# A change to a kernel

A Trainium2 kernel in raw Bass. Each change is traced through the code before it is run; then its result is given, and at the end why.

## The inputs

From the reference program:

~~~python
kernel_name = 'mk_gnn_preln_d2_gnn_r8_21e7b8'
~~~

The reference program's inputs, by name, type and shape:

~~~text
x: float32 [12500, 256]
src: int32 [200000]
dst: int32 [200000]
edge_weight: float32 [200000]
edge_weight1: float32 [200000, 1]
L0_gnn_weight: float32 [256, 256]
L1_gnn_Wq: float32 [256, 256]
L1_gnn_bq: float32 [256]
L1_gnn_Wk: float32 [256, 256]
L1_gnn_bk: float32 [256]
L1_gnn_Wv: float32 [256, 256]
L1_gnn_bv: float32 [256]
L1_gnn_Wo: float32 [256, 256]
L1_gnn_bo: float32 [256]
~~~

## The kernel

This version passes the check below. Parts that the changes do not touch are left out, as marked.

~~~python
from contextlib import ExitStack
import numpy as np
import concourse.bass as bass
from concourse import mybir
P = 128
N = 12500
E = 200000
D = 256
NH = 8
NB = 98
NLAST = N - (NB - 1) * P
T = 1563
J = T + NB - 1
# ... lines 14 to 25 stand in the diff
AX = mybir.AxisListType
class Engine:
    def __init__(self, sem):
        self.sem = sem
        self.count = 0
        self.todo = []
        self.seen = {}
    def waits(self, tokens):
        for t in tokens:
            if t is None:
                continue
            sem, value = t
            if self.seen.get(id(sem), 0) < value:
                self.seen[id(sem)] = value
                self.todo.append(lambda e, sem=sem, value=value: e.wait_ge(sem, value))
    def op(self, fn, *tokens):
        self.waits(tokens)
        self.count += 1
        sem = self.sem
        self.todo.append(lambda e: fn(e).then_inc(sem, 1))
        return (sem, self.count)
    def do(self, fn, *tokens):
        self.waits(tokens)
        self.todo.append(fn)
class Slot:
# ... lines 51 to 53 left out
    def dma(self, eng, fn, *tokens):
        eng.waits(tokens)
        self.count += 16
        sem = self.sem
        eng.todo.append(lambda e: fn(e).then_inc(sem, 16))
# ... lines 59 to 62 left out
def build(nc, x, src, dst, edge_weight, weight, Wq, bq, Wk, bk, Wv, bv, Wo, bo, out, dump=None):
    def dram(name, shape, dt=F32):
        return nc.dram_tensor(name, shape, dt, kind="Internal").ap()
    fields = dram("fields", (JP, 5 * P))
    starts = dram("starts", (JP, P))
    dvec = dram("dvec", (8, JP))
    ivec = dram("ivec", (8, JP), I32)
# ... lines 70 to 75 left out
    kvt = dram("kvt", (NB * P, KVW))
    qt = dram("qt", (NB * P, D))
    x1t = dram("x1t", (NB * P, D))
    with ExitStack() as top:
        top.enter_context(nc.allow_non_contiguous_dma(reason="vectors of one element per partition"))
        def mksem(name):
            return top.enter_context(nc.semaphore(name))
        def sb(stack, name, shape, dt=F32):
            return stack.enter_context(nc.sbuf_tensor(name, shape, dt))
        psum = [top.enter_context(nc.psum_tensor(f"ps{i}", [P, 512], F32)) for i in range(8)]
# ... lines 86 to 95 left out
        def phase(name, program, slots, kept=always):
            with ExitStack() as stack:
                eng = {k: Engine(mksem(f"{name}_{k}")) for k in ("pe", "dve", "act", "pool", "sp")}
                slot = {}
                used = [0, 0]
                for k, n in slots.items():
                    q = k in by_pool
                    while len(kept[q]) < used[q] + n:
                        kept[q].append(Slot(mksem(f"{name}_dma{int(q)}_{len(kept[q])}")))
                    slot[k] = kept[q][used[q]:used[q] + n]
                    used[q] += n
                program(stack, eng, slot)
                block = stack.enter_context(nc.Block())
                for key, deco in (("pe", block.tensor), ("dve", block.vector), ("act", block.scalar),
                                  ("pool", block.gpsimd), ("sp", block.sync)):
                    def run(e, todo=eng[key].todo):
                        for fn in todo:
                            fn(e)
                    deco(run)
        def four(kept, e, name):
            if "regs" not in kept:
                kept["regs"] = [e.alloc_register(f"{name}{i}") for i in range(4)]
            return kept["regs"]
        def bcast(ap, n):
            return ap.rearrange("p (a b) -> p a b", a=1).to_broadcast([P, n, ap.shape[-1]])
# ... lines 121 to 127 left out
        def histogram(stack, en, keyT, ready, name, more=None):
            pe, dve = en["pe"], en["dve"]
            hot = sb(stack, f"hot{name}", [P, 3, W, P], BF16)
            C = sb(stack, f"C{name}", [P, JP])
# ... lines 132 to 148 left out
            scan = None
            for k in range(4):
                n = min(512, T - 512 * k)
                first = scan is None
                scan = dve.op(lambda e, k=k, n=n, first=first: e.tensor_tensor_scan(
# ... lines 154 to 169 left out
        def ranks(stack, en, keyT, ready, name):
            dve = en["dve"]
            C, _, _, t_C = histogram(stack, en, keyT, ready, name)
# ... lines 173 to 180 left out
            def one(t):
# ... lines 182 to 184 left out
            def two(t):
# ... lines 186 to 226 left out
        def start(stack, en, sl):
# ... lines 228 to 232 left out
            ds = sb(stack, "ds", [P, 1])
# ... lines 234 to 236 left out
            t1 = dve.op(lambda e: e.tensor_scalar(ident[:, :], inti[:, :], 0.0, None, ALU.is_equal), a)
# ... lines 238 to 258 left out
            sp.waits([c.token for c in sl["cp"]])
        phase("start", start, {"cp": 3, "ld": 3})
        def sort_pass(k):
            def program(stack, en, sl):
# ... lines 263 to 300 left out
                done = [s.token for s in sl["sc"]]
# ... lines 302 to 313 left out
                sp.waits(done)
# ... lines 315 to 318 left out
        def prep(stack, en, sl):
# ... lines 320 to 380 left out
            for q in (pe, dve, act, pool, sp):
                q.waits([dt, t_fields, prev[0], prev[1]])
            first.close()
            crow = sb(stack, "crow", [P, 13, P])
            def stats():
# ... lines 386 to 391 left out
                for b in range(NB):
                    act.op(lambda e, b=b: e.activation(h[:, b, :], h[:, b, :], ACT.Relu, bias=sc[:, 2, b:b + 1],
                                                       scale=sc[:, 1, b:b + 1]), (dve.sem, dve.count))
# ... lines 395 to 405 left out
            sp.waits([dt, gen.token])
# ... lines 407 to 414 left out
        def l0a(stack, en, sl):
# ... lines 416 to 418 left out
            NT = 20
# ... lines 420 to 426 left out
            with ExitStack() as pre:
                tidx = sb(pre, "tidx", [P, 13], I32)
                bbc = sb(pre, "bbc", [P, JP])
                dl = sb(pre, "dl0", [P, JP])
                si = sb(pre, "si", [P, JP], I32)
                fg = sb(pre, "fg", [P, 2, 5 * P])
# ... lines 433 to 436 left out
                fgfree = [None] * 2
                psfree = [None] * 4
# ... lines 439 to 462 left out
                b4 = dve.op(lambda e: e.tensor_copy(si[:, :], sT[:, :]), psfree[2])
                b4 = dve.op(lambda e: e.tensor_scalar(si[:, :], si[:, :], 7, None, ALU.logical_shift_right), b4)
                b5 = dve.op(lambda e: e.tensor_copy(sdig[:, :], si[:, :]), b4)
            for q in (pe, dve, act, pool, sp):
                q.waits([b3, b5, *psfree, *fgfree, g])
            Ob = sb(stack, "Ob0", [P, 2, W, P], BF16)
            Os = sb(stack, "Os0", [P, 2, W, P], BF16)
            OT = sb(stack, "OT0", [P, NT, P])
# ... lines 471 to 482 left out
            tb = gen.dma(sp, lambda e: e.dma_start(basebc[:, :], bvec.to_broadcast([P, P])), g)
# ... lines 484 to 492 left out
            obtok, ostok, otok, hetok, hedone, rktok, scaled, ranked = ({} for _ in range(8))
# ... lines 494 to 497 left out
            def onehots(w):
                n = min(W, J - w * W)
                j0 = w * W
                obtok[w] = dve.op(lambda e: e.tensor_tensor(
                    Ob[:, w % 2, 0:n, :], bcast(iotab[:, :], n), rows_of(dloc[:, j0:j0 + n]), ALU.is_equal),
                    otok.get((j0 - W) // 4 - 1))
                ostok[w] = dve.op(lambda e: e.tensor_tensor(
                    Os[:, w % 2, 0:n, :], bcast(iotab[:, :], n), rows_of(sdig[:, j0:j0 + n]), ALU.is_equal),
                    ranked.get(j0 - W - 1))
            def columns(j):
                if j >= J:
                    return
                psb = psum[0][:, :].bitcast(BF16)
                w = j // W
                for i in range(4):
                    t = pe.op(lambda e, i=i: e.transpose(psb[:, i * P:(i + 1) * P], Ob[:, w % 2, j % W + i, :],
                                                         identb[:, :]), obtok[w], bank[0])
                bank[0] = otok[j // 4] = act.op(lambda e: e.copy(
                    OT[:, j % NT:j % NT + 4, :], psb[:, 0:4 * P].rearrange("p (j n) -> p j n", n=P)), t,
                    hedone.get(j - NT + 3))
            def products(j):
                if j % 4 == 0:
                    m = min(4, J - j)
                    def ld(e):
                        r = four(vals, e, "l0a")
                        e.load(r[:m], brow[0:1, j:j + m])
                        vals["v"] = [e.snap(x, min_val=0, max_val=NB - 1) for x in r[:m]]
# ... lines 525 to 532 left out
            def weigh(j):
                k = 1 + j % 3
                scaled[j] = bank[k] = act.op(lambda e: e.activation(mt[:, j % NM, 0:D], psum[k][:, 0:D], ACT.Copy,
                                                                    scale=wT[:, j:j + 1]),
# ... lines 537 to 541 left out
                if j % W == W - 1 or j == J - 1:
                    w = j // W
                    n = j % W + 1
                    j0 = w * W
# ... lines 546 to 565 left out
            pool.waits(mfree)
            sp.waits([dt, t_z])
        phase("l0a", l0a, {"gen": 1, "gen2": 1, "fg": 2, "cg": 2, "ms": 3 * W})
        hstack.close()
        def l0b(stack, en, sl):
            pe, dve, act, pool, sp = (en[k] for k in ("pe", "dve", "act", "pool", "sp"))
            (gen,) = sl["gen"]
            acc = sb(stack, "acc0", [P, NB, D])
# ... lines 574 to 590 left out
            O = sb(part, "O1", [P, 2, W, P])
# ... lines 592 to 611 left out
            ofree = [None] * 2
            vs, vd = {}, {}
            mtok, otok, ptok = {}, {}, {}
            S = {"acc": None}
            sp.waits([g])
            dve.waits([az, k])
            def load(w):
                for j in range(w * W, min(J, (w + 1) * W)):
                    if j % 4 == 0:
                        n = min(4, J - j)
                        def lds(e, j=j, n=n):
                            r = four(vs, e, "l0s")
                            e.load(r[:n], rows[0:1, 0, j:j + n])
                            vs["v"] = [e.snap(x, min_val=0, max_val=T - 1) for x in r[:n]]
                        sp.do(lds)
                    mtok[j] = sl["m"][j % NM].dma(sp, lambda e, j=j: e.dma_start(
                        mt[:, j % NM, :], msgs[bass.ds(vs["v"][j % 4] * P, P), :]), mfree[j % NM])
            def onehots(w):
                if w >= NW:
                    return
                j0 = w * W
                n = min(W, J - j0)
                s0 = j0 % NM
                a = dve.op(lambda e: e.tensor_tensor(sl8[:, w % 2, 0:n], mt[:, s0:s0 + n, D], bbc[:, j0:j0 + n],
                                                     ALU.subtract), *[mtok[j] for j in range(j0, j0 + n)])
                otok[w] = dve.op(lambda e: e.tensor_tensor(
                    O[:, w % 2, 0:n, :], bcast(iota[:, :], n), rows_of(sl8[:, w % 2, 0:n]), ALU.is_equal),
                    a, ofree[w % 2])
# ... lines 640 to 646 left out
            def add(j):
                if j % 4 == 0:
                    n = min(4, J - j)
                    def ld(e):
                        r = four(vd, e, "l0d")
                        e.load(r[:n], rows[0:1, 1, j:j + n])
                        vd["v"] = [e.snap(x, min_val=0, max_val=NB - 1) for x in r[:n]]
                    dve.do(ld)
                def fn(e):
                    t = acc[:, bass.ds(vd["v"][j % 4], 1), :].rearrange("p a b -> p (a b)")
                    return e.tensor_tensor(t, t, psum[j % 4][:, 0:D], ALU.add)
                S["acc"] = bank[j % 4] = dve.op(fn, ptok.pop(j), S["acc"])
# ... lines 659 to 669 left out
            for q in (pe, dve, act, pool, sp):
                q.waits([last, t_w, bt, *t_wt, *mfree])
# ... lines 672 to 687 left out
            def x_product(b):
                for f in range(2):
                    m[b] = pe.op(lambda e, f=f: e.matmul(psum[b % 4][:, 0:D], lhsT=acc[:, b, f * P:(f + 1) * P],
                                                         rhs=wts[:, f, :], start=(f == 0), stop=(f == 1)), bank[b % 4])
            def x_add(b):
                a[b] = bank[b % 4] = xfree[b % NX] = dve.op(lambda e: e.tensor_tensor(
                    acc[:, b, :], xt[:, b % NX, :], psum[b % 4][:, 0:D], ALU.add), m[b], l[b])
            def x_stats(b):
                sfree[b % 4] = dve.op(lambda e: e.bn_stats(stt[:, b % 4, :], acc[:, b, :]), a[b], sfree[b % 4])
                sl["st"][b % 4].dma(sp, lambda e: e.dma_start(x1t[b * P:(b + 1) * P, :], acc[:, b, :]), a[b],
# ... lines 698 to 700 left out
            pipeline([x_load, lambda b: None, lambda b: None, x_product, x_add, x_stats, x_aggr], NB)
            nrm = norm_all(dve, act, mv, sc, epst, *sfree, t_eps)
            NY = 3
# ... lines 704 to 706 left out
            kvo = sb(stack, "kvo", [P, NY, KVW])
# ... lines 708 to 712 left out
            ofree = [None] * NY
            def h_norm(b):
                s = b % NY
                hd[b] = act.op(lambda e: e.activation(ht[:, s, :], acc[:, b, :], ACT.Relu, bias=sc[:, 2, b:b + 1],
                                                      scale=sc[:, 1, b:b + 1]), nrm, hfree[s])
            def h_turn(b):
# ... lines 719 to 724 left out
                cp[b] = bank[k] = act.op(lambda e: e.copy(hT[:, b % NY, :], psum[k][:, 0:D]), tr[b], hTfree[b % NY])
# ... lines 726 to 737 left out
            def h_out(b):
                s = b % NY
                k, k2 = 2 + b % 2, 4 + b % 3
                a1 = bank[k] = dve.op(lambda e: e.tensor_tensor(qo[:, s, :], psum[k][:, 0:D], bias[:, 0, :], ALU.add),
                                      qm[b], ofree[s])
                dve.op(lambda e: e.tensor_tensor(kvo[:, s, 0:D], psum[k2][:, 0:D], bias[:, 1, :], ALU.add),
                       km[b], t_one)
                a3 = bank[k2] = dve.op(lambda e: e.tensor_tensor(
                    kvo[:, s, D:KVW].rearrange("p (h d) -> p h d", h=NH)[:, :, 0:32],
                    psum[k2][:, D:2 * D].rearrange("p (h d) -> p h d", h=NH),
                    bias[:, 2, :].rearrange("p (h d) -> p h d", h=NH), ALU.add))
                o = sl["qo"][s]
                o.dma(sp, lambda e: e.dma_start(qt[b * P:(b + 1) * P, :], qo[:, s, :]), a1)
                ofree[s] = o.dma(sp, lambda e: e.dma_start(kvt[b * P:(b + 1) * P, :], kvo[:, s, :]), a3)
            pipeline([h_norm, h_turn, h_products, h_out], NB)
            sp.waits(ofree + [q.token for q in sl["st"]])
        phase("l0b", l0b, {"gen": 1, "m": 3 * W, "w": 3, "x": 6, "st": 4, "qo": 3})
        def l1(stack, en, sl):
            pe, dve, act, pool, sp = (en[k] for k in ("pe", "dve", "act", "pool", "sp"))
            (gen,) = sl["gen"]
            acc = sb(stack, "acc2", [P, NB, NH, 33])
# ... lines 759 to 771 stand in the diff
                tidx = sb(pre, "tidx2", [P, 13], I32)
                same = sb(pre, "same", [P, JP + 1])
                tmp = sb(pre, "tmpI", [P, JP], I32)
                dl = sb(pre, "dl", [P, JP])
                fg = sb(pre, "fg2", [P, 2, 5 * P])
                g = gen.dma(sp, lambda e: e.dma_start(tidx[:, :], ivec[0:1, :].rearrange("a (c p) -> p (a c)", p=P)))
                g = gen.dma(sp, lambda e: e.dma_start(same[:, 1:JP + 1], dvec[3:4, :].to_broadcast([P, JP])))
                fgfree = [None] * 2
                psfree = [None] * 2
                for c in range(13):
                    s = c % 2
                    lf = sl["fg"][s].dma(pool, lambda e, c=c, s=s: e.indirect_dma_start(
                        fg[:, s, :], None, fields, bass.IndirectOffsetOnAxis(ap=tidx[:, c:c + 1], axis=0)),
                        g, fgfree[s])
                    for i, (dstt, k) in enumerate(((dl, 1), (sI, 0), (FT, 3), (LT, 4))):
                        a = pe.op(lambda e, i=i, s=s, k=k: e.transpose(psum[i % 2][:, 0:P],
                                                                       fg[:, s, k * P:(k + 1) * P], ident[:, :]),
                                  lf, psfree[i % 2])
# ... lines 790 to 798 stand in the diff
                    fgfree[s] = a
                a = dve.op(lambda e: e.scalar_tensor_tensor(
                    out=dloc[:, :], in0=same[:, 1:JP + 1], scalar=-float(P), in1=dl[:, :], op0=ALU.mult,
                    op1=ALU.add), psfree[0], psfree[1], g)
                m = dve.op(lambda e: e.memset(same[:, 0:1], -1.0), g)
                t = dve.op(lambda e: e.tensor_copy(tmp[:, :], same[:, 1:JP + 1]), g)
                r0 = dve.op(lambda e: e.tensor_copy(irow[0:1, :], tmp[0:1, :]), t)
# ... lines 806 to 822 stand in the diff
            PM = sb(stack, "PM", [64, P])
            PL = sb(stack, "PL", [P, W, 9])
            absent = sb(stack, "absent", [P, W])
            val = sb(stack, "val", [P, NH, W])
            D0 = sb(stack, "D0", [P, 2, NH, W])
# ... lines 828 to 837 stand in the diff
            dve.waits([az])
            kvfree = [None] * NK
            ofree = [None] * NOF
# ... lines 841 to 848 stand in the diff
            S = {"carry": t_carry, "d0": t_d0}
            def onehots(w):
                n = min(W, J - w * W)
                j0 = w * W
                obtok[w] = dve.op(lambda e: e.tensor_tensor(
                    Ob[:, w % 2, 0:n, :], bcast(iotab[:, :], n),
                    dloc[:, j0:j0 + n].rearrange("p (j a) -> p j a", a=1).to_broadcast([P, n, P]), ALU.is_equal),
                    obfree[w % 2])
            def columns(j):
                if j >= J:
                    return
                psb = psum[0][:, :].bitcast(BF16)
                w = j // W
                for i in range(4):
                    t = pe.op(lambda e, i=i: e.transpose(psb[:, i * P:(i + 1) * P], Ob[:, w % 2, j % W + i, :],
                                                         identb[:, :]), obtok[w], S.get("otp"))
                S["otp"] = otok[j // 4] = act.op(lambda e: e.copy(
                    OT[:, j % NT:j % NT + 4, :], psb[:, 0:4 * P].rearrange("p (j n) -> p j n", n=P)), t,
                    metok.get((j - NT) // W))
            def gather(j):
                if j < J:
                    kvtok[j] = sl["kv"][j % NK].dma(pool, lambda e: e.indirect_dma_start(
                        kv[:, j % NK, :], None, kvt, bass.IndirectOffsetOnAxis(ap=sI[:, j:j + 1], axis=0)),
                        kvfree[j % NK])
            def queries(j):
                if j >= J:
                    return
                if j % 4 == 0:
                    m = min(4, J - j)
                    def lds(e):
                        r = four(vs, e, "l1s")
                        e.load(r[:m], irow[0:1, j:j + m])
                        vs["b"] = [e.snap(x, min_val=0, max_val=NB - 1) for x in r[:m]]
                        r = four(vs.setdefault("B", {}), e, "l1t")
                        e.load(r[:m], irow[32:33, j:j + m])
                        vs["s"] = [e.snap(x, min_val=0, max_val=NQ - 1) for x in r[:m]]
                        r = four(vs.setdefault("C", {}), e, "l1u")
                        e.load(r[:m], irow[64:65, j:j + m])
                        vs["n"] = [e.snap(x, min_val=0, max_val=1) for x in r[:m]]
                    sp.do(lds)
                qtok[j] = sl["q"][j % NQ].dma(sp, lambda e: e.dma_start(
# ... lines 890 to 943 stand in the diff
                        act.waits([ofree[(j0 + i) % NOF]])
                        oftok[j0 + i] = None
                    o = act.op(lambda e, k=k, m=m: e.copy(Of[:, (j0 + k) % NOF:(j0 + k) % NOF + m, :],
                                                          Ob[:, w % 2, k:k + m, :]), obtok[w])
# ... lines 948 to 976 stand in the diff
                    ab = dve.op(lambda e: e.memset(val[:, :, :], 0.0), ab)
                yield
                v = dve.op(lambda e: e.tensor_tensor(
                    val[:, :, 0:n], v9[:, 0:n, 0:NH].rearrange("p j h -> p h j"), bcast(absent[:, 0:n], NH),
                    ALU.add), ab, S.get("scan"))
# ... lines 982 to 989 stand in the diff
                    val[:, :, :].rearrange("p a b -> p (a b)"), 0.0, ALU.add, ALU.max), v, d1)
                yield
                r = S["scan"] = dve.op(lambda e: e.tensor_tensor_scan(
                    ref[:, :, :].rearrange("p a b -> p (a b)")[:, ::-1],
# ... lines 994 to 1006 stand in the diff
                S["carry"] = dve.op(lambda e: e.tensor_copy(carry[:, :], ref[:, :, n - 1]), al)
# ... lines 1008 to 1086 stand in the diff
            wot = kv[:, 1:2, 0:2 * D].rearrange("p a (b d) -> p (a b) d", b=2)
            bias = kv[:, 2, 0:D]
            l = w[0].dma(sp, lambda e: e.dma_start(wraw, Wo.rearrange("(a p) d -> p a d", p=P)), *kvfree)
            bt = w[1].dma(sp, lambda e: e.dma_start(
                bias, bo.rearrange("(a d) -> a d", a=1).to_broadcast([P, D])))
            c = None
            for a in range(2):
                for b in range(2):
                    t = pe.op(lambda e, a=a, b=b: e.transpose(psum[0][:, 0:P], wraw[:, a, b * P:(b + 1) * P],
                                                              ident[:, :]), l, c, S["otp"])
                    c = act.op(lambda e, a=a, b=b: e.copy(wot[:, b, a * P:(a + 1) * P], psum[0][:, 0:P]), t,
                               *kvfree)
            t_wo = c
            rs = sI[:, 0:NB * NH].bitcast(F32).rearrange("p (b h) -> p b h", h=NH)
            a = dve.op(lambda e: e.tensor_scalar(rs, acc[:, :, :, 32], 1e-30, None, ALU.max), S_acc)
            t_rs = dve.op(lambda e: e.reciprocal(rs, rs), a)
# ... lines 1103 to 1109 stand in the diff
            ot = lambda b: kv[:, 3 + b % 3, 0:D]
            oT = lambda b: kv[:, 6 + b % 3, 0:D]
            xt = lambda b: kv[:, 9 + b % 6, 0:D]
            def o_load(b):
                l[b] = sl["x"][b % 6].dma(sp, lambda e: e.dma_start(xt(b), x1t[b * P:(b + 1) * P, :]), xf[b % 6])
            def o_scale(b):
                a[b] = dve.op(lambda e: e.tensor_tensor(
                    ot(b).rearrange("p (h d) -> p h d", h=NH), acc[:, b, :, 0:32],
                    rs[:, b, :].rearrange("p (h a) -> p h a", a=1).to_broadcast([P, NH, 32]), ALU.mult),
                    t_rs, otfr[b % 3])
            def o_turn(b):
# ... lines 1121 to 1124 left out
                c[b] = bank[k] = act.op(lambda e: e.copy(oT(b), psum[k][:, 0:D]), t[b], oTfr[b % 3])
            def o_product(b):
                k = UB[b % 3]
                for f in range(2):
                    m[b] = oTfr[b % 3] = pe.op(lambda e, f=f: e.matmul(
                        psum[k][:, 0:D], lhsT=oT(b)[:, f * P:(f + 1) * P], rhs=wot[:, f, :], start=(f == 0),
                        stop=(f == 1)), c[b], t_wo, bank[k])
                a2[b] = dve.op(lambda e: e.tensor_tensor(xt(b), xt(b), bias, ALU.add), l[b], bt)
            def o_out(b):
                k = UB[b % 3]
                n = P if b < NB - 1 else NLAST
                z = bank[k] = dve.op(lambda e: e.tensor_tensor(xt(b), xt(b), psum[k][:, 0:D], ALU.add), a2[b], m[b])
# ... lines 1137 to 1143 stand in the diff
    import numpy as _np
    import concourse.bacc as _bacc
    from concourse import mybir as _mybir
    from concourse.bass_utils import run_bass_kernel_spmd as _run
    nc = _bacc.Bacc("TRN2", target_bir_lowering=False, num_devices=1)
    arrays, args = {}, []
    for name in _INS:
        a = _np.ascontiguousarray(inputs[name])
        arrays[f"in_{name}"] = a
# ... lines 1153 to 1157 left out
~~~

## The check

Each version is built for the chip and then run in the instruction-level simulator with its race detector on. The run must end, and the outputs must be finite and agree with the reference within bounds. A version can fail by a data race, a semaphore race, a deadlock, NaN or inf, wrong values, a read of memory that it has not written, or a refusal by the build. The simulator fills memory that was never written with NaN and refuses most reads of bytes that still belong to an earlier tile.

## Change 1, to the kernel above

~~~diff
--- before.py
+++ after.py
@@ -14,12 +14,15 @@
 JP = 13 * P
 W = 8
 NW = -(-J // W)
+NQ2 = J // 2
+PERIOD = "XPAXPAXPAAXAXPOXAXAXPAXPXBPBBPBBB"
 KVW = 256 + NH * 33
 ROW = 257
 BIG = 1.0e30
 SCALE = float(np.float32(1.0) / np.sqrt(np.float32(32.0)))
 F32 = mybir.dt.float32
 I32 = mybir.dt.int32
+U8 = mybir.dt.uint8
 BF16 = mybir.dt.bfloat16
 ALU = mybir.AluOpType
 ACT = mybir.ActivationFunctionType
@@ -759,13 +762,13 @@
             irow = sb(stack, "irow", [P, JP], I32)
             sI = sb(stack, "sI", [P, JP], I32)
             dloc = sb(stack, "dloc2", [P, JP], BF16)
-            FT = sb(stack, "FT", [P, JP], BF16)
-            LT = sb(stack, "LT", [P, JP], BF16)
-            link = sb(stack, "link", [P, JP], BF16)
-            link0 = sb(stack, "link0", [P, NW])
-            NK = 20
+            FT = sb(stack, "FT", [P, JP], U8)
+            LT = sb(stack, "LT", [P, JP], U8)
+            link = sb(stack, "link", [P, JP], U8)
+            NK = 22
+            AHEAD = 6
             NQ = 4
-            NOF = 12
+            NOF = 16
             NT = 20
             az = pool.op(lambda e: e.memset(acc[:, :, :, :], 0.0))
             with ExitStack() as pre:
@@ -790,9 +793,6 @@
                         if k == 0:
                             psfree[i % 2] = dve.op(lambda e, i=i, c=c, dstt=dstt: e.tensor_scalar(
                                 dstt[:, c * P:(c + 1) * P], psum[i % 2][:, 0:P], float(N - 1), None, ALU.min), a)
-                        elif k == 3:
-                            psfree[i % 2] = act.op(lambda e, i=i, c=c, dstt=dstt: e.activation(
-                                dstt[:, c * P:(c + 1) * P], psum[i % 2][:, 0:P], ACT.Copy, scale=-BIG), a)
                         else:
                             psfree[i % 2] = act.op(lambda e, i=i, c=c, dstt=dstt: e.copy(
                                 dstt[:, c * P:(c + 1) * P], psum[i % 2][:, 0:P]), a)
@@ -806,17 +806,15 @@
                 r1 = dve.op(lambda e: e.tensor_scalar(irow[32:33, :], tmp[32:33, :], NQ - 1, None, ALU.bitwise_and), t)
                 a = dve.op(lambda e: e.tensor_tensor(dl[:, :], same[:, 1:JP + 1], same[:, 0:JP], ALU.not_equal), a, m)
                 r2 = dve.op(lambda e: e.tensor_copy(irow[64:65, :], dl[64:65, :]), a)
-                t1 = dve.op(lambda e: e.tensor_scalar(link[:, :], dl[:, :], -BIG, None, ALU.mult), a)
-                t_pre = dve.op(lambda e: e.tensor_scalar(
-                    link0[:, :], dl[:, :].rearrange("p (w i) -> p w i", i=W)[:, 0:NW, 0], -BIG, None, ALU.mult), a)
+                t1 = dve.op(lambda e: e.tensor_copy(link[:, :], dl[:, :]), a)
             for q in (pe, dve, act, pool, sp):
-                q.waits([r0, r1, r2, t1, t_pre, psfree[0], psfree[1], fgfree[0], fgfree[1]])
+                q.waits([r0, r1, r2, t1, psfree[0], psfree[1], fgfree[0], fgfree[1]])
             kv = sb(stack, "kv", [P, NK, KVW], F32)
             qb = sb(stack, "qb", [P, NQ, D])
             Ob = sb(stack, "Ob", [P, 2, W, P], BF16)
             Of = sb(stack, "Of", [P, NOF, P])
             OT = sb(stack, "OT2", [P, NT, P])
-            prod = sb(stack, "prod", [P, 2, D])
+            prod = sb(stack, "prod", [P, 2, 2, D])
             sims = sb(stack, "sims", [P, 2, NH, W])
             FB = sb(stack, "FB", [P, NH, W])
             FS = sb(stack, "FS", [64, P])
@@ -828,10 +826,11 @@
             fw = sb(stack, "fw", [P, NH, W])
             ref = sb(stack, "ref", [P, NH, W])
             carry = sb(stack, "carry", [P, NH])
+            cut = sb(stack, "cut", [P, 1])
             alpha = sb(stack, "alpha", [P, 2, NH])
             dd = sb(stack, "dd", [P, NH, W])
             pp = sb(stack, "pp", [P, 2, NH, W])
-            pv = sb(stack, "pv", [P, 2, NH * 33])
+            pv = sb(stack, "pv", [P, 4, NH * 33])
             t_carry = dve.op(lambda e: e.memset(carry[:, :], -BIG))
             t_d0 = act.op(lambda e: e.activation(D0[:, :, :, :].rearrange("p a b c -> p (a b c)"), iota[:, :],
                                                  ACT.Copy, scale=0.0, bias=-BIG))
@@ -841,8 +840,9 @@
             obfree = [None] * 2
             obtok, metok = {}, {}
             prodfree = [None] * 2
-            qefree = [None] * 3
-            ufree = [None] * 2
+            qefree = [None] * 2
+            ufree = [None] * 4
+            ufull = [None] * 4
             qdone = {}
             kvtok, qtok, otok, qetok, simtok, simfree, oftok = {}, {}, {}, {}, {}, {}, {}
             vs, vp, vd = {}, {}, {}
@@ -890,54 +890,60 @@
                     qb[:, bass.ds(vs["s"][j % 4], 1), :].rearrange("p a d -> p (a d)"),
                     qt[bass.ds(vs["b"][j % 4] * P, P), :], cond=vs["n"][j % 4],
                     bounds_check="skip_entire_dma"), qdone.get(j - NQ))
-            def expand(j):
-                if j >= J:
+            def expand(q):
+                if q >= NQ2:
                     return
-                if j % 4 == 0:
-                    m = min(4, J - j)
+                if q % 2 == 0:
                     def ldp(e):
                         r = four(vp, e, "l1p")
-                        e.load(r[:m], irow[32:33, j:j + m])
-                        vp["s"] = [e.snap(x, min_val=0, max_val=NQ - 1) for x in r[:m]]
+                        e.load(r[:4], irow[32:33, 2 * q:2 * q + 4])
+                        vp["s"] = [e.snap(x, min_val=0, max_val=NQ - 1) for x in r[:4]]
                     pe.do(ldp)
-                qetok[j] = qdone[j] = pe.op(lambda e: e.matmul(
-                    psum[1 + j % 3][:, 0:D], lhsT=OT[:, j % NT, :],
-                    rhs=qb[:, bass.ds(vp["s"][j % 4], 1), :].rearrange("p a d -> p (a d)"), start=True, stop=True),
-                    otok[j // 4], qtok[j], qefree[j % 3])
+                for j in (2 * q, 2 * q + 1):
+                    qetok[q] = qdone[j] = pe.op(lambda e, j=j: e.matmul(
+                        psum[1 + q % 2][:, j % 2 * D:j % 2 * D + D], lhsT=OT[:, j % NT, :],
+                        rhs=qb[:, bass.ds(vp["s"][j % 4], 1), :].rearrange("p a d -> p (a d)"), start=True,
+                        stop=True), otok[j // 4], qtok[j], qefree[q % 2])
             def scores(w):
                 n = min(W, J - w * W)
-                for i in range(n):
-                    j = w * W + i
-                    gather(j + 4)
-                    queries(j + 3)
-                    if i == 2 and w + 1 < NW:
-                        onehots(w + 1)
-                        columns(j + 6)
-                    if i == 5:
-                        columns(j + 7)
-                    expand(j + 2)
-                    pr = dve.op(lambda e, j=j: e.tensor_tensor(
-                        prod[:, j % 2, :], psum[1 + j % 3][:, 0:D],
-                        kv[:, j % NK, 0:D], ALU.mult), qetok.pop(j), kvtok[j], prodfree[j % 2])
-                    qefree[j % 3] = pr
+                for c in range(n // 2):
+                    q = w * W // 2 + c
+                    j = 2 * q
+                    for k in range(j + AHEAD, j + AHEAD + 2):
+                        gather(k)
+                    if c == 2 and w + 1 < NW:
+                        columns(w * W + W)
+                    if c == 3:
+                        columns(w * W + W + 4)
+                    expand(q + 1)
+                    queries(j + 6)
+                    queries(j + 7)
+                    s = j % NK
+                    pr = qefree[q % 2] = dve.op(lambda e: e.tensor_tensor(
+                        prod[:, q % 2, :, :], psum[1 + q % 2][:, :].rearrange("p (a d) -> p a d", a=2),
+                        kv[:, s:s + 2, 0:D], ALU.mult), qetok.pop(q), kvtok[j], kvtok[j + 1], prodfree[q % 2])
                     yield
-                    r = prodfree[j % 2] = dve.op(lambda e, j=j, w=w, i=i: e.tensor_reduce(
-                        sims[:, w % 2, :, i], prod[:, j % 2, :].rearrange("p (h d) -> p h d", h=NH), AX.X,
+                    r = prodfree[q % 2] = dve.op(lambda e: e.tensor_reduce(
+                        sims[:, w % 2, :, 2 * c:2 * c + 2].rearrange("p h i -> p i h"),
+                        prod[:, q % 2, :, :].rearrange("p a (h d) -> p a h d", h=NH), AX.X,
                         ALU.add), pr, simfree.get(w - 2))
-                    if n < W and i == n - 1:
-                        r = dve.op(lambda e, w=w, n=n: e.memset(sims[:, w % 2, :, n:W], 0.0), r)
+                    if n < W and c == n // 2 - 1:
+                        r = dve.op(lambda e: e.memset(sims[:, w % 2, :, n:W], 0.0), r)
                     simtok[w] = r
                     yield
             def softmax(w):
                 n = min(W, J - w * W)
                 j0 = w * W
-                fb = act.op(lambda e: e.copy(FB[:, :, :], bcast(FT[:, j0:j0 + W], NH)), S.get("tf"))
-                d1 = act.op(lambda e: e.copy(D0[:, 0, :, 1:W], bcast(link[:, j0 + 1:j0 + W], NH)), S.get("scan"),
-                            S["d0"])
-                d2 = act.op(lambda e: e.copy(D0[:, 1, :, 0:W - 1], bcast(link[:, j0 + 1:j0 + W], NH)))
-                tf = S["tf"] = pe.op(lambda e: e.transpose(psum[4][0:64, P:2 * P],
+                fb = act.op(lambda e: e.activation(FB[:, :, :], bcast(FT[:, j0:j0 + W], NH), ACT.Copy,
+                                                     scale=-BIG), S.get("tf"))
+                d1 = act.op(lambda e: e.activation(D0[:, 0, :, 1:W], bcast(link[:, j0 + 1:j0 + W], NH), ACT.Copy,
+                                                     scale=-BIG), S.get("scan"), S["d0"])
+                d2 = act.op(lambda e: e.activation(D0[:, 1, :, 0:W - 1], bcast(link[:, j0 + 1:j0 + W], NH),
+                                                     ACT.Copy, scale=-BIG))
+                d3 = act.op(lambda e: e.activation(cut[:, :], link[:, j0:j0 + 1], ACT.Copy, scale=-BIG), S.get("al"))
+                tf = S["tf"] = pe.op(lambda e: e.transpose(psum[3][0:64, P:2 * P],
                                                            FB[:, :, :].rearrange("p a b -> p (a b)"), ident[:, :]),
-                                     fb, S.get("b4"))
+                                     fb, S.get("d"))
                 for k in range(0, n, 4):
                     m = min(4, n - k)
                     for i in range(k, k + m):
@@ -948,29 +954,28 @@
                     for i in range(k, k + m):
                         oftok[j0 + i] = o
                 obfree[w % 2] = o
-                ts = pe.op(lambda e: e.transpose(psum[4][0:64, 0:P],
+                ts = pe.op(lambda e: e.transpose(psum[3][0:64, 0:P],
                                                  sims[:, w % 2, :, :].rearrange("p a b -> p (a b)"), ident[:, :]),
                            simtok[w])
-                fs = act.op(lambda e: e.copy(FS[:, :], psum[4][0:64, P:2 * P]), tf, ts, S.get("pm"))
+                fs = act.op(lambda e: e.copy(FS[:, :], psum[3][0:64, P:2 * P]), tf, ts, S.get("pm"))
                 yield
-                pm = S["pm"] = dve.op(lambda e: e.tensor_tensor_scan(PM[:, :], FS[:, :], psum[4][0:64, 0:P], 0.0,
+                pm = S["pm"] = dve.op(lambda e: e.tensor_tensor_scan(PM[:, :], FS[:, :], psum[3][0:64, 0:P], 0.0,
                                                                      ALU.add, ALU.max), fs, ts, S.get("tb"))
-                tb = S["tb"] = pe.op(lambda e: e.transpose(psum[4][:, 2 * P:2 * P + 64], PM[:, :],
+                tb = S["tb"] = pe.op(lambda e: e.transpose(psum[3][:, 2 * P:2 * P + 64], PM[:, :],
                                                            ident[0:64, 0:64]), pm)
                 l2 = act.op(lambda e: e.copy(PL[:, :, NH], LT[:, j0:j0 + W]), S.get("m9"))
                 yield
-                pl = S["b4"] = dve.op(lambda e: e.tensor_tensor(
+                pl = dve.op(lambda e: e.tensor_tensor(
                     PL[:, :, 0:NH].rearrange("p j h -> p h j"),
-                    psum[4][:, 2 * P:2 * P + 64].rearrange("p (h j) -> p h j", h=NH),
+                    psum[3][:, 2 * P:2 * P + 64].rearrange("p (h j) -> p h j", h=NH),
                     bcast(LT[:, j0:j0 + W], NH), ALU.mult), tb, S.get("m9"))
                 for i in range(n):
-                    m9 = pe.op(lambda e, i=i: e.matmul(psum[5][:, i * 9:(i + 1) * 9], lhsT=Of[:, (j0 + i) % NOF, :],
+                    m9 = pe.op(lambda e, i=i: e.matmul(psum[3][:, 320 + i * 9:320 + (i + 1) * 9], lhsT=Of[:, (j0 + i) % NOF, :],
                                                        rhs=PL[:, i, :], start=True, stop=True),
                                pl, l2, oftok[j0 + i], S.get("d"))
                 S["m9"] = m9
                 yield
-                yield
-                v9 = psum[5][:, 0:W * 9].rearrange("p (j k) -> p j k", k=9)
+                v9 = psum[3][:, 320:320 + W * 9].rearrange("p (j k) -> p j k", k=9)
                 ab = dve.op(lambda e: e.tensor_scalar(absent[:, 0:n], v9[:, 0:n, NH], BIG, -BIG, ALU.mult, ALU.add),
                             m9)
                 if n < W:
@@ -982,8 +987,8 @@
                 S["val"] = v
                 yield
                 v = dve.op(lambda e: e.scalar_tensor_tensor(
-                    out=val[:, :, 0], in0=carry[:, :], scalar=link0[:, w:w + 1], in1=val[:, :, 0], op0=ALU.add,
-                    op1=ALU.max), v, S["carry"])
+                    out=val[:, :, 0], in0=carry[:, :], scalar=cut[:, :], in1=val[:, :, 0], op0=ALU.add,
+                    op1=ALU.max), v, S["carry"], d3)
                 yield
                 f = dve.op(lambda e: e.tensor_tensor_scan(
                     fw[:, :, :].rearrange("p a b -> p (a b)"), D0[:, 0, :, :].rearrange("p a b -> p (a b)"),
@@ -994,13 +999,13 @@
                     D0[:, 1, :, :].rearrange("p a b -> p (a b)")[:, ::-1],
                     fw[:, :, :].rearrange("p a b -> p (a b)")[:, ::-1], 0.0, ALU.add, ALU.max), f, d2, S.get("me"))
                 for i in range(n):
-                    me = pe.op(lambda e, i=i: e.matmul(psum[5][:, 128 + i * NH:128 + (i + 1) * NH],
+                    me = pe.op(lambda e, i=i: e.matmul(psum[3][:, 392 + i * NH:392 + (i + 1) * NH],
                                                        lhsT=OT[:, (j0 + i) % NT, :], rhs=ref[:, :, i], start=True,
                                                        stop=True), r, S.get("d"))
                 metok[w] = S["me"] = me
                 yield
-                al = dve.op(lambda e: e.scalar_tensor_tensor(
-                    out=alpha[:, 0, :], in0=carry[:, :], scalar=link0[:, w:w + 1], in1=ref[:, :, 0], op0=ALU.add,
+                al = S["al"] = dve.op(lambda e: e.scalar_tensor_tensor(
+                    out=alpha[:, 0, :], in0=carry[:, :], scalar=cut[:, :], in1=ref[:, :, 0], op0=ALU.add,
                     op1=ALU.subtract), r, S.get("ex"))
                 ex = S["ex"] = act.op(lambda e: e.activation(alpha[:, 1, :], alpha[:, 0, :], ACT.Exp, scale=SCALE),
                                       al, S.get("resc"))
@@ -1008,79 +1013,107 @@
                 yield
                 d = S["d"] = simfree[w] = dve.op(lambda e: e.tensor_tensor(
                     dd[:, :, 0:n], sims[:, w % 2, :, 0:n],
-                    psum[5][:, 128:128 + n * NH].rearrange("p (j h) -> p h j", h=NH), ALU.subtract), me,
+                    psum[3][:, 392:392 + n * NH].rearrange("p (j h) -> p h j", h=NH), ALU.subtract), me,
                     S.get("pp"))
                 S["pp"] = act.op(lambda e: e.activation(pp[:, w % 2, :, 0:n], dd[:, :, 0:n], ACT.Exp, scale=SCALE),
-                                 d, S.get(f"ppf{w % 2}"))
-                yield
-                def rescale(e):
-                    r = four(vd, e, "l1d")
-                    e.load(r[:1], irow[0:1, j0:j0 + 1])
-                    b = e.snap(r[0], min_val=0, max_val=NB - 1)
-                    t = acc[:, bass.ds(b, 1), :, :].rearrange("p a h d -> p (a h) d")
-                    return e.tensor_tensor(t, t, alpha[:, 1, :].rearrange("p (h a) -> p h a", a=1)
-                                           .to_broadcast([P, NH, 33]), ALU.mult)
-                S["acc"] = S["resc"] = dve.op(rescale, ex, S.get("acc"))
+                                 d, S.get(f"ppf{w % 2}"), S.get(f"ppd{w % 2}"))
                 yield
             def sums(w):
                 n = min(W, J - w * W)
                 utok = {}
-                def weigh(i):
+                def load(i):
+                    def ld(e):
+                        r = four(vd, e, "l1d")
+                        e.load(r[:4], irow[0:1, w * W + i:w * W + i + 4])
+                        vd["v"] = [e.snap(x, min_val=0, max_val=NB - 1) for x in r[:4]]
+                    dve.do(ld)
+                def rescale(e):
+                    t = acc[:, bass.ds(vd["v"][0], 1), :, :].rearrange("p a h d -> p (a h) d")
+                    return e.tensor_tensor(t, t, alpha[:, 1, :].rearrange("p (h a) -> p h a", a=1)
+                                           .to_broadcast([P, NH, 33]), ALU.mult)
+                def weigh(c):
+                    i = 2 * c
                     j = w * W + i
-                    p = kvfree[j % NK] = dve.op(lambda e: e.tensor_tensor(
-                        pv[:, j % 2, :].rearrange("p (h d) -> p h d", h=NH),
-                        kv[:, j % NK, D:KVW].rearrange("p (h d) -> p h d", h=NH),
-                        pp[:, w % 2, :, i:i + 1].to_broadcast([P, NH, 33]), ALU.mult),
-                        S["pp"], S.get(f"pv{j % 2}"), kvtok.pop(j))
-                    utok[i] = S[f"pv{j % 2}"] = ofree[j % NOF] = pe.op(lambda e: e.matmul(
-                        psum[6 + j % 2][:, 0:NH * 33], lhsT=Of[:, j % NOF, :], rhs=pv[:, j % 2, :], start=True,
-                        stop=True), p, ufree[j % 2])
-                    S[f"ppf{w % 2}"] = p
+                    if c % 2 == 0:
+                        for k in range(2):
+                            p = kvfree[(j + k) % NK] = pool.op(lambda e, k=k: e.tensor_tensor(
+                                pv[:, (j + k) % 4, :].rearrange("p (h d) -> p h d", h=NH),
+                                kv[:, (j + k) % NK, D:KVW].rearrange("p (h d) -> p h d", h=NH),
+                                pp[:, w % 2, :, i + k:i + k + 1].to_broadcast([P, NH, 33]), ALU.mult),
+                                S["pp"], ufull[(j + k) % 4], kvtok.pop(j + k))
+                            sumup(i + k, p)
+                        S[f"ppf{w % 2}"] = p
+                    else:
+                        p = kvfree[j % NK] = kvfree[(j + 1) % NK] = dve.op(lambda e: e.tensor_tensor(
+                            pv[:, j % 4:j % 4 + 2, :].rearrange("p a (h d) -> p a h d", h=NH),
+                            kv[:, j % NK:j % NK + 2, D:KVW].rearrange("p a (h d) -> p a h d", h=NH),
+                            pp[:, w % 2, :, i:i + 2].rearrange("p h (a b) -> p a h b", b=1)
+                            .to_broadcast([P, 2, NH, 33]), ALU.mult),
+                            S["pp"], ufull[j % 4], ufull[(j + 1) % 4], kvtok.pop(j), kvtok.pop(j + 1))
+                        for k in range(2):
+                            sumup(i + k, p)
+                        S[f"ppd{w % 2}"] = p
+                def sumup(i, p):
+                    j = w * W + i
+                    utok[i] = ufull[j % 4] = ofree[j % NOF] = pe.op(lambda e: e.matmul(
+                        psum[4 + j % 4][:, 0:NH * 33], lhsT=Of[:, j % NOF, :], rhs=pv[:, j % 4, :], start=True,
+                        stop=True), p, ufree[j % 4])
                 def add(i):
                     j = w * W + i
-                    if i % 4 == 0:
-                        m = min(4, n - i)
-                        def ld(e):
-                            r = four(vd, e, "l1d")
-                            e.load(r[:m], irow[0:1, j:j + m])
-                            vd["v"] = [e.snap(x, min_val=0, max_val=NB - 1) for x in r[:m]]
-                        dve.do(ld)
+                    if i == 4:
+                        load(4)
                     def fn(e):
                         t = acc[:, bass.ds(vd["v"][i % 4], 1), :, :].rearrange("p a h d -> p (a h d)")
-                        return e.tensor_tensor(t, t, psum[6 + j % 2][:, 0:NH * 33], ALU.add)
-                    S["acc"] = ufree[j % 2] = dve.op(fn, utok.pop(i), S["acc"])
+                        return e.tensor_tensor(t, t, psum[4 + j % 4][:, 0:NH * 33], ALU.add)
+                    S["acc"] = ufree[j % 4] = dve.op(fn, utok.pop(i), S["acc"])
+                load(0)
+                S["acc"] = S["resc"] = dve.op(rescale, S["ex"], S.get("acc"))
                 weigh(0)
                 yield
-                for i in range(1, n):
-                    weigh(i)
+                weigh(1)
+                yield
+                for i in (0, 1):
+                    add(i)
                     yield
-                    add(i - 1)
+                if n > 4:
+                    weigh(2)
                     yield
-                add(n - 1)
-                yield
+                for i in (2, 3):
+                    add(i)
+                    yield
+                if n > 4:
+                    weigh(3)
+                    yield
+                    for i in range(4, n):
+                        add(i)
+                        yield
+            for j in range(AHEAD):
+                gather(j)
             for j in range(4):
-                gather(j)
-            for j in range(3):
                 queries(j)
             onehots(0)
             columns(0)
             columns(4)
             expand(0)
-            expand(1)
-            for w in range(NW + 1):
-                one = scores(w) if w < NW else iter(())
-                two = softmax(w - 1) if w >= 1 else iter(())
-                three = sums(w - 1) if w >= 1 else iter(())
-                turns = 0
-                live = True
-                while live:
-                    live = next(one, 1) is None
-                    if next(two, 1) is None:
-                        live = True
+            queries(4)
+            queries(5)
+            done = iter(())
+            later = done
+            for w in range(NW + 2):
+                steps = {"P": scores(w) if w < NW else done, "X": softmax(w - 1) if 1 <= w <= NW else done,
+                         "A": later, "B": sums(w - 1) if 1 <= w <= NW else done}
+                for k in PERIOD:
+                    if k == "O":
+                        if w + 1 < NW:
+                            onehots(w + 1)
                     else:
-                        for _ in range(4):
-                            live = (next(three, 1) is None) or live
-                    turns += 1
+                        next(steps[k], None)
+                for k in "XP":
+                    assert next(steps[k], 1) == 1
+                for _ in steps["A"]:
+                    pass
+                later = steps["B"]
+            assert next(later, 1) == 1
             S_acc = S["acc"]
             w = sl["w"]
             wraw = kv[:, 0:1, 0:2 * D].rearrange("p a (b d) -> p (a b) d", b=2)
@@ -1103,7 +1136,7 @@
             for q in (dve, act, sp):
                 q.waits(kvfree)
             UB = (3, 6, 7)
-            pe.waits([*qefree, *ufree])
+            pe.waits([*qefree, *ufree, S["d"]])
             bank = {k: None for k in range(1, 8)}
             otfr, oTfr, xf = [None] * 3, [None] * 3, [None] * 6
             l, a, t, c, m, a2 = ({} for _ in range(6))
@@ -1137,7 +1170,7 @@
                 xf[b % 6] = sl["o"][b % 6].dma(sp, lambda e: e.dma_start(out[b * P:b * P + n, :], xt(b)[0:n, :]), z)
             pipeline([o_load, lambda b: None, o_scale, o_turn, o_product, o_out], NB)
             sp.waits(xf)
-        phase("l1", l1, {"gen": 1, "fg": 2, "kv": 20, "q": 4, "w": 2, "x": 6, "o": 6})
+        phase("l1", l1, {"gen": 1, "fg": 2, "kv": 22, "q": 4, "w": 2, "x": 6, "o": 6})
 _INS = ["x", "src", "dst", "edge_weight", "L0_gnn_weight", "L1_gnn_Wq", "L1_gnn_bq", "L1_gnn_Wk", "L1_gnn_bk",
         "L1_gnn_Wv", "L1_gnn_bv", "L1_gnn_Wo", "L1_gnn_bo"]
 def kernel(**inputs):
~~~

### Trace

1. Hunks in order.
 - Constants: J = 1563+97 = 1660, NW = 208 (last window n=4), NQ2 = 830; adds `PERIOD` and `U8`.
 - l1 buffers: `FT`, `LT`, `link` become U8, `link0` goes, NK is 22, NOF 16, AHEAD 6.
 - Transposes: the scaled copy for `FT` becomes a plain copy; `link` becomes 0/1; the `t_pre` wait goes.
 - Growth: `prod`, `pv`, new `cut`.
 - `expand`/`scores`: pairs, banks 1 and 2, new order of `queries`.
 - `softmax`: -BIG applied on ACT, banks 4 and 5 folded into bank 3, `cut` for `link0`.
 - `sums`: rescale moves in, weighing is split between Pool and DVE, banks 4 to 7, four `pv` slots.
 - Driver: fixed string, NW+2 trips, asserts. Tail: `pe.waits` gains `S["d"]`; 22 kv semaphores.

2. Do the asserts hold? `PERIOD` has 10 X, 8 P, 8 A, 6 B, one O. `scores` yields 2 per chunk, 8 for n=8, 4 for n=4, so the ninth `next` gives 1. `softmax` yields after fs, l2, m9, ab, val, the stt, f, me, carry, pp: 10, and the eleventh gives 1. `sums` yields 12 for n=8: six B, then the rest in the next trip's A. Trip 208 starts `sums(207)`, trip 209 finishes it and leaves `later = done`. All hold.

3. Does `sums` start before its inputs exist? The tenth X is position 25 and the first B is 26, so `S["pp"]` and `S["ex"]` belong to the same window. The tail in A runs `weigh(3)` at position 6 of the next trip, while the next `pp` is emitted at 25. No mixing.

4. Deadlock: each token in a wait was returned by an operation emitted earlier, and each engine follows its list in order, so emission order is itself a valid schedule. For queries, `queries(4)` waits on `qdone[0]` from `expand(0)`, which of the queries needs only `queries(0)` and `(1)`. Chunk 0 emits `expand(1)` (j=2,3), then `queries(6)` and `(7)` waiting on `qdone[2]` and `[3]`. No cycle is available.

5. Query slots: chunk j emits `queries(j+6)` with `qdone[j+2]`, just set by `expand(q+1)`. Block run b has slot b&3, and run b-4 ended at least four j earlier, so `qdone.get(j-NQ)` covers it. The last `ldp` loads irow 1656:1660, in bounds.

6. Is a stale `kvfree` read when `gather` is emitted? Chunk j emits gather(j+6), whose slot belonged to j-16: the same chunk two windows back. For w=5, c=3, j=46: gather(52) reuses slot 8, held by j=30, window 3, `weigh(3)`. That is emitted at position 6 of trip 5; chunk 3 starts at the seventh P, position 27. Chunks 0 to 2 were weighed in trip 4's B. Pairs never split, since 22 is even. Does Pool's token cover the DVE read of K? Pool waited on pp, which waited on `d`, a DVE operation after those products. Covered.

7. `OT` with NT=20: columns(8w+12) overwrites entries of window w-1 and uses `metok[w-1]`, set at the eighth X, position 20; the call is at 27. columns(8w+8) uses `metok[w-2]`, from the trip before. `expand` reads on PE precede the `me` matmuls. It also needs `obtok[w+1]`: O is position 15 and chunk 2 begins at 21. `obfree` for that slot is set at X position 1. Ordered.

8. Bank 3 now holds columns 0:128 (ts), 128:256 (tf), 256:320 (tb), 320:392 (m9) and 392:456 (me). The Trainium skill's page on PSUM says that two engines on the same bank and quadrant collide even at disjoint columns. Order: tf waits on `S.get("d")`, ts follows on PE, fs waits on both, pm on fs, tb on pm, pl on tb, m9 on pl, ab on m9, the val add comes before r, me waits on r, d on me, and the next tf on d. Every change of engine has a wait. Every matmul there is start and stop, so clearing the bank's bits destroys no sum.

9. Banks 1 and 2: both halves are written, and the product waits on the second matmul's token; `qefree[(q+1)%2]` at `expand(q+1)` is the product of q-1. Banks 4 to 7: weigh0 fills 4,5, weigh1 6,7, add0 and add1 come before weigh2, add2 and add3 before weigh3, and the next window starts after the A steps have finished this one. `ufree` is fresh every time. In the tail, `S["d"]` closes bank 3, the two lists the others.

10. Pool weighing: `pv`, `kv` and `pp` are all in SBUF, so the skill's ban on GpSimd touching PSUM is kept. Pool owns `pv` slots 0,1 and DVE 2,3; each waits on `ufull`. The `pp` rewrite waits on `ppf` and `ppd` of two windows back, and both exist by then. Does the DVE form have too many dimensions? Its free shape is [2,8,33], three patterns, which the skill gives for tensor_tensor; both inputs start at partition 0.

11. `cut`: d3 writes it before its first read (`v` waits d3) and waits on the previous `al`, its last reader. `alpha[:,1]`: ex waits on `resc`, rescale on ex. `sims` writes wait on `simfree.get(w-2)`; the padding memset covers 4:8. `Of` with 16 slots reuses window w-2, whose sums are fully emitted.

12. Values: `absent` is v9·BIG-BIG, which needs `LT` to be 0/1; `link` comes from `not_equal`. `FT` was multiplied by -BIG as a flag. U8 holds 0 and 1 exactly, and ACT restores -BIG. Rescale of window w comes after all adds of w-1 and before its own, with `load(0)` just ahead.

13. Space in bytes per partition: acc 103488; irow and sI 13312; dloc 3328; the U8 three 4992; kv 45760; qb 4096; Ob 4096; Of 8192; OT 10240; prod 4096; sims through D0 2880; fw, ref, carry, cut, alpha, dd, pp 1380; pv 4224. Sum 210084. ident, iota, identb and iotab add about 1536: 211620. The skill's limit is about 208 KiB, leaving about 1,200. The other top-level buffers, in lines left out, are not known. The net growth is 4548, and nothing printed exceeds the limit.

14. Weighing: no fault was found. The riskiest new access is sharing bank 3, closed by tf's `S.get("d")` and the chain in step 8; next is the kv reuse, closed in step 6. The remaining doubt is the narrow space. The forecast is a pass.

Verdict before the run: it passes the check (chance of passing: 83 in 100).

### Result

The version read memory that it had not written, or went out of bounds.

~~~text
RuntimeError: Attempt to read data for sbuf tensor kv (id: 131) accessed memory that's potentially conflicting with
  - tmpI (line 87, 
~~~

## Trying a fix

The cut message reports a read of `kv` (id: 131) on bytes of `tmpI`; its line 87 is the allocation inside `sb`. `Engine.op` only stores `fn`, which runs after all generators have finished. The change dropped the defaults, so both bare `lambda e:` in `scores` see the last `q`, `s` and `c`. In window 0 every product therefore uses q=3, s=6, although the first waits only for `kvtok[0]` and `kvtok[1]`. Slot 6 starts at 6*2080 = 12480 bytes; without padding, `tmpI` spans 6712 to 13368 from the same base, so unwritten slot 6 meets it. Each lambda must freeze its loop values where its waits are chosen. The reduction has the same slip with `q` and `c`. The other new lambdas read fixed arguments, per-call locals or bound defaults.

~~~diff
--- before.py
+++ after.py
@@ -920,9 +920,9 @@
                     queries(j + 7)
                     s = j % NK
-                    pr = qefree[q % 2] = dve.op(lambda e: e.tensor_tensor(
+                    pr = qefree[q % 2] = dve.op(lambda e, q=q, s=s: e.tensor_tensor(
                         prod[:, q % 2, :, :], psum[1 + q % 2][:, :].rearrange("p (a d) -> p a d", a=2),
                         kv[:, s:s + 2, 0:D], ALU.mult), qetok.pop(q), kvtok[j], kvtok[j + 1], prodfree[q % 2])
                     yield
-                    r = prodfree[q % 2] = dve.op(lambda e: e.tensor_reduce(
+                    r = prodfree[q % 2] = dve.op(lambda e, q=q, c=c: e.tensor_reduce(
                         sims[:, w % 2, :, 2 * c:2 * c + 2].rearrange("p h i -> p i h"),
                         prod[:, q % 2, :, :].rearrange("p a (h d) -> p a h d", h=NH), AX.X,
~~~

Each product now reads the bank and the two `kv` slots that its waits name, and each reduction fills its own two columns of `sims`. The patch adds no operation, wait or byte, and the allocation had already been passed. The run stopped at an early read, so a later fault in the shared bank 3, the Pool weighing or the unsigned-byte flags could still be hidden. Recounting their tokens found none. Chance of passing: 88 in 100.

The patched version passed the check.

The run confirms that freezing the loop values cures the fault; the patched version was not run on a chip. It adds no wait and gives up no part of the change. The two lambda edits were tested only together. "both bare `lambda e:`" is false: the padding `memset` in `scores` is a third, and it reads only the fixed `w` and `n`. "waits only for `kvtok[0]` and `kvtok[1]`" is also false: the first product waits for `qetok.pop(0)` too.

## Why change 1 failed

The rule is Python's: a free variable of a lambda is read when the body runs, and `run` calls the stored bodies after tracing, while wait tokens are evaluated at once. Before the change, `lambda e, j=j:` and `lambda e, j=j, w=w, i=i:` froze the operands at the trip that chose the waits.

On a chip. By the code, each full window would write only columns 6:8 of `sims`, leave 0:6 unwritten, and use one `kv` pair four times, three of them without the right waits.

The trace in hindsight. Steps 6, 9 and 11 rest on one false assumption. Step 9 said "the product waits on the second matmul's token", and step 6 treated the read of a chunk as a read of that chunk's own slot; both took the operand indices to be those of the trip that emitted the lambda. Step 11's account of `sims` made the same assumption. No step asked when the lambda body runs.

The diff showed the clue: the defaults stand in the removed lines and are missing from the new ones, while the new `expand` in the same hunk has `j=j` and the new `weigh` has `k=k`.

Step 14's riskiest access, bank 3, was not the fault; the patched version leaves it as it was and passes. The forecast of a pass was false for the version with change 1. The byte total of 210084 and the yield counts hold on recount.

To carry over. Where instructions are stored as closures and issued after tracing, check in every rewritten loop that each lambda binds every outer variable that it reads and that is reassigned before the body runs, by a default or through the arguments of a helper called once per trip, especially where the diff drops `j=j`; a wait evaluated at once can then belong to a different trip from the operand.
